# A change to a kernel

A Trainium2 kernel in raw Bass. Each change is traced through the code before it is run; then its result is given, and at the end why.

## The inputs

From the reference program:

~~~python
kernel_name = 'mk_decoder_postln_d4_seqx_r8_d5ea24'
~~~

The reference program's inputs, by name, type and shape:

~~~text
x: float32 [32, 64, 128]
ctx_1024: float32 [32, 64, 128]
mask_1x1xSxS2_bk0: bool [1, 1, 64, 64]
mask_Bx1x1xS2_ik0: int32 [32, 1, 1, 64]
mask_1x1xSxS2_ik0: int32 [1, 1, 64, 64]
L0_attn_wq: float32 [128, 128]
L0_attn_bq: float32 [128]
L0_attn_wk: float32 [128, 128]
L0_attn_bk: float32 [128]
L0_attn_wv: float32 [128, 128]
L0_attn_bv: float32 [128]
L0_attn_wo: float32 [128, 128]
L0_attn_bo: float32 [128]
L0_xattn_Wq_c: float32 [128, 128]
L0_xattn_bq_c: float32 [128]
L0_xattn_Wk_s: float32 [128, 128]
L0_xattn_bk_s: float32 [128]
L0_xattn_Wv_s: float32 [128, 128]
L0_xattn_bv_s: float32 [128]
L0_xattn_Wq_s: float32 [128, 128]
L0_xattn_bq_s: float32 [128]
L0_xattn_Wk_c: float32 [128, 128]
L0_xattn_bk_c: float32 [128]
L0_xattn_Wv_c: float32 [128, 128]
L0_xattn_bv_c: float32 [128]
L0_xattn_Wg: float32 [128, 256]
L0_xattn_bg: float32 [128]
L0_ffn_wqkv: float32 [2, 128, 1536]
L0_ffn_q_scale: float32 [2, 64]
L0_ffn_k_scale: float32 [2, 64]
L0_ffn_wo: float32 [2, 512, 128]
L0_ffn_ln_g: float32 [2, 128]
L0_ffn_ln_b: float32 [2, 128]
L0_ffn_w1: float32 [2, 128, 682]
L0_ffn_b1: float32 [2, 682]
L0_ffn_w2: float32 [2, 341, 128]
L0_ffn_b2: float32 [2, 128]
L1_attn_wq: float32 [1024, 128]
L1_attn_w_kv_down: float32 [64, 128]
L1_attn_w_k_up: float32 [1024, 64]
L1_attn_w_v_up: float32 [1024, 64]
L1_attn_wo: float32 [128, 1024]
L1_xattn_Wq: float32 [128, 128]
L1_xattn_Wk: float32 [128, 128]
L1_xattn_Wv: float32 [128, 128]
L1_xattn_Wo: float32 [128, 128]
L1_xattn_bo: float32 [128]
L1_ffn_Wr: float32 [8, 128]
L1_ffn_br: float32 [8]
L1_ffn_W1: float32 [8, 512, 128]
L1_ffn_b1: float32 [8, 512]
L1_ffn_W2: float32 [8, 128, 512]
L1_ffn_b2: float32 [8, 128]
L2_attn_Wq: float32 [128, 128]
L2_attn_bq: float32 [128]
L2_attn_Wk: float32 [128, 128]
L2_attn_bk: float32 [128]
L2_attn_Wv: float32 [128, 128]
L2_attn_bv: float32 [128]
L2_attn_Wo: float32 [128, 128]
L2_attn_bo: float32 [128]
L2_xattn_Wq: float32 [128, 128]
L2_xattn_bq: float32 [128]
L2_xattn_Wk: float32 [128, 128]
L2_xattn_bk: float32 [128]
L2_xattn_Wv: float32 [128, 128]
L2_xattn_bv: float32 [128]
L2_xattn_Wo: float32 [128, 128]
L2_xattn_bo: float32 [128]
L2_ffn_gate_w: float32 [128, 8]
L2_ffn_gate_b: float32 [8]
L2_ffn_w1: float32 [8, 128, 512]
L2_ffn_b1: float32 [8, 512]
L2_ffn_w2: float32 [8, 512, 128]
L2_ffn_b2: float32 [8, 128]
L3_attn_Wq: float32 [128, 128]
L3_attn_bq: float32 [128]
L3_attn_Wk: float32 [128, 128]
L3_attn_bk: float32 [128]
L3_attn_Wv: float32 [128, 128]
L3_attn_bv: float32 [128]
L3_attn_Wo: float32 [128, 128]
L3_attn_bo: float32 [128]
L3_attn_token_positions: int32 [256]
L3_xattn_Wq: float32 [128, 128]
L3_xattn_bq: float32 [128]
L3_xattn_Wk: float32 [128, 128]
L3_xattn_bk: float32 [128]
L3_xattn_Wv: float32 [128, 128]
L3_xattn_bv: float32 [128]
L3_ffn_kernel: bfloat16 [128, 128]
L3_ffn_input_scale: float32 [1]
L3_ffn_kernel_scale: float32 [1]
L3_ffn_bias: bfloat16 [128]
~~~

## The kernel

This version passes the check below. Parts that the changes do not touch are left out, as marked.

~~~python
from contextlib import ExitStack
import numpy as np
import concourse.bass as bass
from concourse import mybir
F32 = mybir.dt.float32
BF16 = mybir.dt.bfloat16
FP8 = mybir.dt.float8e4
U8 = mybir.dt.uint8
I32 = mybir.dt.int32
U32 = mybir.dt.uint32
ALU = mybir.AluOpType
ACT = mybir.ActivationFunctionType
X_AXIS = mybir.AxisListType.X
ds = bass.ds
P = 128
B, S, D = 32, 64, 128
TILES = B * S // P
SEQS = P // S
STREAMS = (0, 1)
# ... lines 20 to 50 left out
FIRES = {
# ... lines 52 to 56 left out
    "mixed": ATTN + (L0_CROSS,), "sums_inverted": ATTN + (L0_CROSS,), "heads_normal": ATTN + (L0_CROSS,),
    "heads_turned": (L0_CROSS,), "headsT_ready": WIDE + (L0_CROSS,), "y_ready": FINISHED,
# ... lines 59 to 84 left out
def program(nc, packs, dram, out):
    with ExitStack() as ctx:
        def sb(name, shape, dt=F32):
            return ctx.enter_context(nc.sbuf_tensor(name, shape, dt))
        def sem(name):
            return ctx.enter_context(nc.semaphore(name))
# ... lines 91 to 100 left out
        for early, late in LATE.items():
            first = 0
            for n in late:
                rows, cols = packs[n][0].shape
                weights[n] = weights[early][0:rows, first:first + cols]
                first += cols
        def part(pack, name):
            first, cols = packs[pack][1][name]
            return weights[pack][:, first:first + cols]
# ... lines 110 to 122 left out
        VALUES64 = SEQS * 8 * 2 * 64
        SCRATCH = 7 * BIG + VALUES64
        arena = sb("arena", [P, 2 * SCRATCH])
        def big(s, k, cols=1024):
            at0 = s * SCRATCH + k * BIG
            return arena[:, at0:at0 + cols]
# ... lines 129 to 158 left out
        ps = [ctx.enter_context(nc.psum_tensor(f"ps{s}", [P, 4, 512], F32)) for s in STREAMS]
        def bank(s, b, lo=0, hi=512):
            return ps[s][:, b, lo:hi]
        def pair(s, b):
            return ps[s][:, b:b + 2, :].rearrange("p a n -> p (a n)")
        signal = {n: sem(n) for n in FIRES}
# ... lines 165 to 200 left out
            def tile(self, s):
                return self.v + s
# ... lines 203 to 225 left out
                def tile(lag):
                    t = at_turn((lag - n + 1) // 2)
                    return [] if t is None else [(t, (n - lag) % 2)]
# ... lines 229 to 254 left out
        def mm(o, lhsT, rhs, start=True, stop=True):
            return nc.tensor.matmul(o, lhsT, rhs, start=start, stop=stop, skip_group_check=True)
# ... lines 257 to 271 left out
        def turn_x_act(t, s, shifted):
            t.wait("x_turned", s)
            if not shifted:
                nc.scalar.copy(xT[s][:, :], bank(s, 0, 0, P)).then_inc(signal["xT_ready"], 1)
                return
            nc.scalar.copy(shT[s][0:S, :], ps[s][0:S, 0, 0:P])
            up = shT[s][S:P, :].rearrange("p (b t) -> p b t", b=SEQS)
            nc.scalar.copy(up[:, :, 1:S], ps[s][S:P, 0, 0:P].rearrange("p (b t) -> p b t", b=SEQS)[:, :, 0:S - 1])\
# ... lines 280 to 284 left out
        def finish_vector(t, y, dst, ready="y_ready", outer=False, src=None):
            sum_vector(t, y, dst, ready, outer, src)
            if t.ph not in KEPT:
                norm_vector(t, dst)
        def sum_vector(t, y, dst, ready="y_ready", outer=False, src=None):
            kept = t.ph in KEPT
            src = src if src is not None else state
            for s in STREAMS:
                t.wait(ready, s)
# ... lines 294 to 328 left out
        def softmax_vector(t, heads, streams=STREAMS):
            half = heads // 2
            for s in streams:
                t.wait("scores_ready", s)
                sc = ps[s][:, 2:4, 0:half * S].rearrange("p a (h k) -> p a h k", h=half)
# ... lines 334 to 339 left out
        def exp_scalar(t, heads, scale, streams=STREAMS):
            n = heads * S
            for s in streams:
                t.wait("scores_shifted", s)
                nc.scalar.activation(probs(s)[:, 0:n], probs(s)[:, 0:n], ACT.Exp, scale=scale)\
                    .then_inc(signal["probs_ready"], 1)
        def probsT_scalar(t, heads, streams=STREAMS):
            n = heads * S
            for s in streams:
                t.wait("probs_turned", s)
                nc.scalar.copy(probsT(s)[:, 0:n], pair(s, 2)[:, 0:n]).then_inc(signal["probsT_ready"], 1)
        def turn_probs_pe(t, heads, streams=STREAMS, ready="probs_ready"):
            for s in streams:
                t.wait(ready, s)
                for j in range(heads // 2):
                    last = nc.tensor.transpose(pair(s, 2)[:, j * P:(j + 1) * P], probs(s)[:, j * P:(j + 1) * P], ident)
                last.then_inc(signal["probs_turned"], 1)
# ... lines 357 to 384 left out
        def narrow_pool(pool):
            def run(phases):
# ... lines 387 to 398 left out
                def spread_keys(t, s):
                    t.wait("qk_ready", s)
                    nc.gpsimd.tensor_tensor(
                        keys_wide(s).rearrange("p (b h t) -> p b h t", b=SEQS, h=8),
                        key8(s).rearrange("p (b t) -> p b t", b=SEQS).unsqueeze(2).broadcast_to([P, SEQS, 8, S]),
                        part("const", "own_head").unsqueeze(1).unsqueeze(3).broadcast_to([P, SEQS, 8, S]),
# ... lines 405 to 435 left out
        def narrow_tensor(pe):
            def run(phases):
# ... lines 438 to 441 left out
                def project(t, s):
                    ph, w = t.ph, PREFIX[t.ph]
                    src = cs[s] if ph in GIVEN_CTX else xT[s]
                    kinds = [("wq", xT[s]), ("wk", src)]
                    if ph in ROPED:
                        kinds += [("wq_swapped", xT[s]), ("wk_swapped", src)]
                    for n, (name, rhs) in enumerate(kinds):
                        last = mm(bank(s, 0, n * P, (n + 1) * P), part(w, name), rhs[:, :])
                    last.then_inc(signal["projected"], 1)
                def project_values(t, s):
                    ph, w = t.ph, PREFIX[t.ph]
                    src = cs[s] if ph in GIVEN_CTX else xT[s]
                    for par in range(2):
                        for b in range(SEQS):
                            last = mm(ps[s][par * S:(par + 1) * S, 0, b * S:(b + 1) * S],
                                      src[:, b * S:(b + 1) * S], part(w, "wv")[:, par * S:(par + 1) * S])
                    last.then_inc(signal["v_projected"], 1)
                def score(t, s):
# ... lines 460 to 468 left out
                    for half in range(2):
                        rows = slice(half * S, (half + 1) * S)
                        for b in range(SEQS):
                            last = mm(ps[s][b * S:(b + 1) * S, 2 + half, :], query8(s)[rows, b * S:(b + 1) * S],
                                      keys_wide(s)[rows, b * 512:(b + 1) * 512], start=not opened)
                    last.then_inc(signal["scores_ready"], 1)
                def mix(t, s):
                    t.wait("values_ready", s)
                    for b in range(SEQS):
                        for odd in range(2):
                            for g in range(4):
                                j = 2 * g + odd
                                mm(ps[s][32 * g:32 * (g + 1), 1, b * S:(b + 1) * S], values_of(s, b, j),
                                   probsT(s)[:, j * P + b * S:j * P + (b + 1) * S], start=odd == 0, stop=odd == 1)
                    for odd in range(2):
                        for g in range(4):
                            j = 2 * g + odd
                            last = mm(ps[s][32 * g:32 * (g + 1), 1, P:2 * P], sum_cols[:, odd, :],
                                      probsT(s)[:, j * P:(j + 1) * P], start=odd == 0, stop=odd == 1)
                    last.then_inc(signal["mixed"], 1)
                def body(tail, middle, front):
                    if middle and not tail:
                        pe.wait_ge(bias_kept, biases_kept(phases))
                    for s in STREAMS:
                        if tail:
                            tail.wait("probsT_ready", s)
                            mix(tail, s)
# ... lines 496 to 504 left out
                    for s in STREAMS:
                        if front:
                            front.wait("xT_ready", s)
                            project(front, s)
                        if middle:
                            turn_probs_pe(middle, H8, streams=(s,))
                        if s == 0 and tail:
                            for o in STREAMS:
                                tail.wait("heads_normal", o)
# ... lines 514 to 523 left out
                for k, ph in enumerate(phases):
# ... lines 525 to 527 left out
                    mm(o, ones_row[:, :], part("rows", row), start=ph in (L1_CROSS, L3_CROSS))\
# ... lines 529 to 537 left out
        def narrow_scalar(act):
            def run(phases):
# ... lines 540 to 542 left out
                def body(tail, middle, front):
                    if middle and not tail:
                        act.wait_ge(values_blank, narrow_runs(phases))
                    if middle:
                        for s in STREAMS:
# ... lines 548 to 550 left out
                            for par in range(2):
                                rows = slice(par * S, (par + 1) * S)
                                last = nc.scalar.copy(
                                    values8(s)[rows, :, :].rearrange("p x (o c) -> p x o c", o=2)
                                    [:, :, :, par * HD8:(par + 1) * HD8],
                                    ps[s][rows, 0, 0:P].rearrange("p (x o d) -> p x o d", x=8, o=2))
                            last.then_inc(signal["values_ready"], 1)
                    if middle:
                        exp_scalar(middle, H8, scale, streams=(0,))
# ... lines 560 to 562 left out
                    if middle:
                        exp_scalar(middle, H8, scale, streams=(1,))
# ... lines 565 to 573 left out
                for k, ph in enumerate(phases):
                    nc.scalar.copy(y_bias(k), bias_bank[:, k * P:(k + 1) * P]).then_inc(bias_kept, 1)
# ... lines 576 to 591 left out
        def narrow_vector(dve):
            def run(phases):
                for ph in phases:
                    dve.wait_ge(loaded[PREFIX[ph]], 16)
                def queries_and_keys(t, s):
                    ph, w = t.ph, PREFIX[t.ph]
                    t.wait("projected", s)
                    if ph in ROPED:
                        table = part("const", "rope8").rearrange("p (f t) -> p f t", f=2)
                        for n in range(4):
                            last = nc.vector.scalar_tensor_tensor(
                                out=roped(s)[:, n * P:(n + 1) * P].rearrange("p (b t) -> p b t", b=SEQS),
                                in0=bank(s, 0, n * P, (n + 1) * P).rearrange("p (b t) -> p b t", b=SEQS),
                                scalar=part(w, "bias")[:, n:n + 1],
                                in1=table[:, n // 2:n // 2 + 1, :].broadcast_to([P, SEQS, S]),
# ... lines 607 to 619 left out
                def normal_heads(t, s):
# ... lines 621 to 623 left out
                    nc.vector.tensor_tensor(outT[s][:, 0, :], bank(s, 1, 0, P), heads_out[s][:, :], ALU.mult)\
                        .then_inc(signal["heads_normal"], 1)
                def body(tail, middle, front):
                    for s in STREAMS:
                        if tail:
                            normal_heads(tail, s)
                        if middle:
                            softmax_vector(middle, H8, streams=(s,))
# ... lines 632 to 647 left out
        def queryT(s):
            return big(s, 3)
        def keyT(s):
            return big(s, 4)
        def headsT(s):
            return probsT(s)
        def values_plain(s):
            return probsT(s)[:, 512:1024].rearrange("p (b c d) -> p b c d", b=SEQS, c=4)
        def latent_keys(s):
            return big(s, 7, SEQS * S).rearrange("p (b l) -> p b l", b=SEQS)
# ... lines 658 to 665 left out
        def score_wide(t, s, heads, keys, swapped=()):
            half = heads // 2
            for k in range(2):
                mm(bank(s, 2 + k, 0, half * S), ident16[:, :],
                   causal16[:, :].unsqueeze(1).broadcast_to([P, half, S]), stop=False)
            for j in range(half):
                for par in range(2):
                    rows = slice(par * S, (par + 1) * S)
                    for b in range(SEQS):
                        cols = slice(j * P + b * S, j * P + (b + 1) * S)
                        at_head = j ^ 1 if b in swapped else j
                        last = mm(ps[s][b * S:(b + 1) * S, 2 + par, at_head * S:(at_head + 1) * S],
                                  queryT(s)[rows, cols], keys[rows, cols], start=False)
            last.then_inc(signal["scores_ready"], 1)
        def project_output(t, s, half, wo):
            for j in range(half):
                last = mm(bank(s, 3, 0, P), headsT(s)[:, j * P:(j + 1) * P],
                          wo[:, j * D:(j + 1) * D], start=(j == 0), stop=(j == half - 1))
            last.then_inc(signal["y_ready"], 1)
        def rope_wide(tables, x, straight, swapped):
            x, straight, swapped = (z.rearrange("p (n h d) -> p n h d", n=2, h=8) for z in (x, straight, swapped))
# ... lines 687 to 689 left out
            nc.vector.tensor_tensor(swapped[:, :, :, 0:32], x[:, :, :, 32:64], table(1, 0, 32), ALU.mult)
            return nc.vector.tensor_tensor(swapped[:, :, :, 32:64], x[:, :, :, 0:32], table(1, 32, 64), ALU.mult)
        def row_sums(t, s, heads):
            t.wait("probs_ready", s)
            nc.vector.reduce_sum(row_sum[s][:, 0:heads],
                                 probs(s)[:, 0:heads * S].rearrange("p (h k) -> p h k", h=heads), X_AXIS)\
                .then_inc(signal["sums_ready"], 1)
            t.wait("sums_ready", s)
            nc.vector.reciprocal(inv_sum[s][:, 0:heads], row_sum[s][:, 0:heads])\
                .then_inc(signal["sums_inverted"], 1)
# ... lines 700 to 704 left out
            t.wait("ln_mean", s)
            nc.vector.tensor_scalar(var_eps[s][:, :], moments[s][:, 1:2], EPS, None, ALU.add)\
                .then_inc(signal["ln_var"], 1)
        def norm_tile(t, s):
            t.wait("ln_rstd", s)
            nc.vector.tensor_scalar(tile_of(state, t, s), total[s][:, :],
                                    moments[s][:, 0:1], rstd[s][:, 0:1], ALU.subtract, ALU.mult)\
                .then_inc(tile_done, 1)
        def normal_probs(eng, t, s, heads):
            t.wait("sums_inverted", s)
            per_head = probs(s)[:, 0:heads * S].rearrange("p (h k) -> p h k", h=heads)
            eng.tensor_tensor(per_head, per_head, inv_sum[s][:, 0:heads].unsqueeze(2).broadcast_to([P, heads, S]),
                              ALU.mult).then_inc(signal["heads_normal"], 1)
        def f_pack(ph):
            return {F0_ATTN: "fa0", F1_ATTN: "fa1"}[ph]
        def f_pool(pool):
            def steps(ph):
                src = state if ph == F0_ATTN else inner
                def stage(t, s):
                    t.wait_before("x_turned", s, first="x_turned")
                    t.wait_phase_before(s)
                    stage_pool(t, s, src)
                def inverse_norms(t, s):
                    t.wait("norms_floor", s)
                    nc.gpsimd.tensor_tensor(inv_norm[s][:, :], sq_floor[s][:, :], minus_half[:, :], ALU.pow)\
                        .then_inc(signal["norms_inv"], 1)
                def rope_sum(t, s):
                    t.wait("q_parts", s)
                    nc.gpsimd.tensor_tensor(roped(s), roped(s), rope_swapped(s), ALU.add)\
                        .then_inc(signal["q_rotated"], 1)
# ... lines 735 to 743 stand in the diff
        def f_tensor(pe):
            def steps(ph):
                w = f_pack(ph)
                def turn_x(t, s):
                    t.wait_before("unit_ready", s, first="hnT_ready")
                    turn_x_pe(t, s)
                def project(t, s):
                    t.wait_before("values_ready", s, first="gelu_ready")
                    t.wait("xT_ready", s)
                    for k in range(2):
                        last = mm(bank(s, k), shT[s][:, :], part(w, "wqk")[:, k * 512:(k + 1) * 512])
                    last.then_inc(signal["q_projected"], 1)
                def project_values(t, s):
# ... lines 757 to 763 stand in the diff
                    t.wait_last(s)
                    t.wait("q_rotated", s)
# ... lines 766 to 802 stand in the diff
            def steps(ph):
                def turned_x(t, s):
                    t.wait_before("v_projected", s, first="h_turned")
                    turn_x_act(t, s, shifted=True)
                def square(t, s):
                    t.wait("q_projected", s)
                    nc.scalar.activation(squares(s), pair(s, 0), ACT.Square).then_inc(signal["squares"], 1)
                def queries(t, s):
                    t.wait("q_turned", s)
                    nc.scalar.copy(queryT(s), pair(s, 2)).then_inc(signal["qT_ready"], 1)
                def heads_mixed(t, s):
                    t.wait("mixed", s)
                    nc.scalar.copy(headsT(s)[:, 0:512], bank(s, 2)).then_inc(signal["headsT_ready"], 1)
                def values(t, s):
                    t.wait_before("mixed", s)
                    t.wait("v_projected", s)
# ... lines 819 to 838 stand in the diff
            def steps(ph):
                tables = rope_f[0 if ph == F0_ATTN else 1][:, :].rearrange("p (f n d) -> p f n d", f=2, n=2)
                src = state if ph == F0_ATTN else inner
                def norms(t, s):
                    t.wait("squares", s)
                    nc.vector.reduce_sum(sq_sum[s][:, :], squares(s).rearrange("p (h d) -> p h d", h=16),
                                         X_AXIS).then_inc(signal["norms_sq"], 1)
                    t.wait("norms_sq", s)
                    nc.vector.tensor_scalar(sq_floor[s][:, :], sq_sum[s][:, :], 1e-24, None, ALU.max)\
                        .then_inc(signal["norms_floor"], 1)
                def unit(t, s):
                    t.wait("norms_inv", s)
                    nc.vector.tensor_tensor(key_rotated(s).rearrange("p (h d) -> p h d", h=16),
                                            pair(s, 0).rearrange("p (h d) -> p h d", h=16),
                                            inv_norm[s][:, :].unsqueeze(2).broadcast_to([P, 16, 64]),
                                            ALU.mult).then_inc(signal["unit_ready"], 1)
                def rotate(t, s):
                    t.wait_before("q_turned", s)
                    t.wait("unit_ready", s)
                    rope_wide(tables, key_rotated(s), roped(s), rope_swapped(s)).then_inc(signal["q_parts"], 1)
                def add(t, s):
                    t.wait("y_ready", s)
# ... lines 861 to 879 stand in the diff
            def steps(ph):
                def stage(t, s):
                    t.wait_before("x_turned", s, first="x_turned")
                    t.wait_phase_before(s)
                    stage_pool(t, s, state)
                def query_sum(t, s):
                    t.wait("q_parts", s)
                    nc.gpsimd.tensor_tensor(roped(s), roped(s), rope_swapped(s), ALU.add)\
                        .then_inc(signal["q_rotated"], 1)
                def key_sum(t, s):
                    t.wait("k_parts", s)
                    nc.gpsimd.tensor_tensor(key_rotated(s), key_rotated(s), rope_swapped(s), ALU.add)\
                        .then_inc(signal["k_rotated"], 1)
                def norm_bias(t, s):
                    norm_pool(t, s)
                    t.wait("ln_rstd", s, alone=True)
                    nc.gpsimd.tensor_scalar(ln_bias[s][:, :], moments[s][:, 0:1], rstd[s][:, 0:1], -1.0,
                                            ALU.mult, ALU.mult).then_inc(signal["ln_bias"], 1)
                def step(tile):
                    for t, s in tile(0):
                        stage(t, s)
                    for t, s in tile(3):
                        normal_probs(nc.gpsimd, t, s, 16)
                    for t, s in tile(4):
                        norm_bias(t, s)
                    for t, s in tile(1):
                        key_sum(t, s)
                    for t, s in tile(0):
                        query_sum(t, s)
                return step
            return steps
        def l1_tensor(pe):
            def steps(ph):
                def turn_x(t, s):
                    t.wait_before("values_ready", s, first="hnT_ready")
                    turn_x_pe(t, s)
# ... lines 916 to 924 left out
                def project_keys(t, s):
                    t.wait("q_parts", s)
                    for k in range(2):
                        rows = slice(k * S, (k + 1) * S)
                        last = mm(bank(s, k), latentT[s][rows, :], part("a1", "k_up")[rows, k * 512:(k + 1) * 512])
                    last.then_inc(signal["k_projected"], 1)
                def turn_queries(t, s):
                    t.wait("q_rotated", s)
                    t.wait("k_parts", s)
                    turn_heads_pe(t, s, roped(s), "q_turned", first=0)
# ... lines 935 to 938 left out
                def project_latent(t, s):
                    t.wait("kT_ready", s, alone=True)
                    for b in range(SEQS):
                        for par in range(2):
                            last = mm(ps[s][par * S:(par + 1) * S, 0, b * S:(b + 1) * S],
                                      xT[s][:, b * S:(b + 1) * S], part("a1", "down")[:, 0:S])
                    last.then_inc(signal["v_projected"], 1)
                def score(t, s):
                    t.wait_before("res_sum", s, first="res_sum")
                    t.wait("kT_ready", s)
                    score_wide(t, s, 16, keyT(s), swapped=(1,))
                def mix(t, s):
                    t.wait("values_ready", s, alone=True)
                    t.wait("probsT_ready", s, alone=True)
                    probs_of = probsT(s).rearrange("p (c b q) -> p c b q", c=8, b=SEQS)
                    for par in range(2):
                        for b in range(SEQS):
                            rows = slice(par * S, (par + 1) * S)
                            turned = slice((par ^ b) * S, ((par ^ b) + 1) * S)
                            last = mm(ps[s][turned, 2 + b, :], latent_keys(s)[rows, b, :], probs_of[rows, :, b, :])
                    last.then_inc(signal["mixed"], 1)
                def output(t, s):
                    t.wait("headsT_ready", s)
                    project_output(t, s, 8, value_out())
                def step(tile):
                    for t, s in tile(0):
                        turn_x(t, s)
                    for t, s in tile(3):
                        turn_probs_pe(t, 16, streams=(s,), ready="heads_normal")
                    for t, s in tile(0):
                        compress(t, s)
                    for t, s in tile(1):
                        turn_queries(t, s)
                    for t, s in tile(0):
                        project_queries(t, s)
                    for t, s in tile(3):
                        mix(t, s)
# ... lines 976 to 986 left out
        def l1_scalar(act):
            def steps(ph):
                def turned_x(t, s):
                    t.wait_first("up_ready", s)
                    turn_x_act(t, s, shifted=False)
                def latent(t, s):
                    t.wait("latent_projected", s)
                    nc.scalar.copy(latentT[s], bank(s, 1, 0, P)).then_inc(signal["latent_ready"], 1)
                def queries(t, s):
                    t.wait("q_turned", s)
                    nc.scalar.copy(queryT(s), pair(s, 0)).then_inc(signal["qT_ready"], 1)
                def keys(t, s):
                    t.wait("k_turned", s)
                    nc.scalar.copy(keyT(s), pair(s, 0)).then_inc(signal["kT_ready"], 1)
                def values(t, s):
                    t.wait_before("mixed", s)
                    t.wait("v_projected", s)
                    nc.scalar.copy(latent_keys(s).rearrange("p b l -> p (b l)"), bank(s, 0, 0, P))\
                        .then_inc(signal["values_ready"], 1)
                def heads_mixed(t, s):
                    t.wait("mixed", s)
                    nc.scalar.copy(headsT(s).rearrange("p (c b q) -> p b c q", c=8, b=SEQS),
                                   ps[s][:, 2:4, :].rearrange("p b (c q) -> p b c q", c=8))\
                        .then_inc(signal["headsT_ready"], 1)
# ... lines 1011 to 1014 left out
                def step(tile):
                    for t, s in tile(0):
                        turned_x(t, s)
# ... lines 1018 to 1020 left out
                    for t, s in tile(3):
                        probsT_scalar(t, 16, streams=(s,))
                    for t, s in tile(1):
                        queries(t, s)
                    for t, s in tile(3):
                        heads_mixed(t, s)
                    for t, s in tile(2):
                        exp_scalar(t, 16, 0.125, streams=(s,))
# ... lines 1029 to 1033 left out
        def l1_vector(dve):
            def steps(ph):
# ... lines 1036 to 1051 left out
                def step(tile):
                    for t, s in tile(0):
                        rotate_queries(t, s)
                    for t, s in tile(2):
                        row_sums(t, s, 16)
# ... lines 1057 to 1061 left out
                    for t, s in tile(1):
                        softmax_vector(t, 16, streams=(s,))
# ... lines 1064 to 1111 left out
        def glu_tensor(pe):
            def steps(ph):
                w = glu_pack(ph)
                def turn_x(t, s):
                    t.wait_before("hnT_ready", s, first="unit_ready")
                    turn_x_pe(t, s)
# ... lines 1118 to 1125 left out
                def up(t, s):
# ... lines 1127 to 1129 left out
                    for side in range(2):
                        first = 0 if side else HID
                        for n, k in enumerate(HCH):
                            last = mm(ps[s][0:k, 1 + side, n * P:(n + 1) * P],
# ... lines 1134 to 1146 left out
                def step(tile):
                    for t, s in tile(0):
                        turn_x(t, s)
# ... lines 1150 to 1159 left out
        def glu_scalar(act):
            def steps(ph):
                w = glu_pack(ph)
                def turned_x(t, s):
                    t.wait_before("h_turned", s, first="v_projected")
                    turn_x_act(t, s, True)
# ... lines 1166 to 1171 left out
                def gelu(t, s):
                    t.wait("up_ready", s)
                    for n, k in enumerate(HCH):
                        last = nc.scalar.activation(gelu_out(s)[0:k, n * P:(n + 1) * P],
                                                    ps[s][0:k, 1, n * P:(n + 1) * P], ACT.Gelu,
                                                    bias=part(w, "b1")[0:k, 3 + n:4 + n])
                    last.then_inc(signal["gelu_ready"], 1)
                def step(tile):
                    for t, s in tile(0):
                        turned_x(t, s)
# ... lines 1182 to 1187 left out
        def glu_vector(dve):
            def steps(ph):
# ... lines 1190 to 1204 left out
                def gated(t, s):
                    t.wait_before("y_ready", s)
                    t.wait("gelu_ready", s)
                    for n, k in enumerate(HCH):
                        last = nc.vector.scalar_tensor_tensor(
                            out=gated_out(s)[0:k, n * P:(n + 1) * P], in0=ps[s][0:k, 2, n * P:(n + 1) * P],
# ... lines 1211 to 1247 left out
        def chain_tensor(pe):
            def run(phases):
                for n in ("fa0", "fg0", "fa1", "fg1", "a1"):
                    pe.wait_ge(loaded[n], 16)
                for c in range(8):
                    for par in range(2):
                        rows = slice(par * S, (par + 1) * S)
                        mm(pair(1, 0)[rows, c * D:(c + 1) * D], part("a1", "wv")[rows, c * S:(c + 1) * S],
                           part("a1", "wo")[rows, c * D:(c + 1) * D])
                for n, ph in enumerate(GLU):
                    last = mm(bank(1, 2, n * D, (n + 1) * D), ones_row[:, :], part("rows", glu_pack(ph) + "_b2"))
# ... lines 1259 to 1265 left out
        def chain_scalar(act):
            def run(phases):
# ... lines 1268 to 1270 left out
                nc.scalar.copy(value_out(), pair(1, 0))
                for n, ph in enumerate(GLU):
                    last = nc.scalar.copy(glu_bias(ph), bank(1, 2, n * D, (n + 1) * D))
# ... lines 1274 to 1285 left out
        def both_values(s):
            return big(s, 1, SEQS * 2 * D).rearrange("p (b w d) -> p b w d", b=SEQS, w=2)
# ... lines 1288 to 1297 left out
        def cross0_pool(pool):
            def steps(ph):
# ... lines 1300 to 1311 left out
                def paths_difference(t, s):
                    t.wait_before("res_sum", s)
                    t.wait("heads_normal", s)
# ... lines 1315 to 1329 left out
        def cross0_tensor(pe):
            def steps(ph):
# ... lines 1332 to 1334 left out
                for way, name in enumerate(("x0_bv_s", "x0_bv_c")):
                    last = mm(bank(0, 3, way * D, (way + 1) * D), ones_row[:, :], part("rows", name))
                last.then_inc(x0_bias_made, 1)
                pe.wait_ge(x0_bias_kept, 1)
                def turn_x(t, s):
                    t.wait_before("values_ready", s)
                    turn_x_pe(t, s)
                def project(t, s):
                    t.wait_before("qk_ready", s)
                    t.wait("xT_ready", s)
                    for n, (name, src) in enumerate((("wq_c", xT[s]), ("wk_s", cs[s]), ("wq_s", cs[s]),
                                                     ("wk_c", xT[s]))):
                        last = mm(bank(s, 1, n * P, (n + 1) * P), part("x0", name), src[:, :])
                    last.then_inc(signal["projected"], 1)
                def project_values(t, s):
                    for way, (name, src) in enumerate((("wv_s", cs[s]), ("wv_c", xT[s]))):
                        for b in range(SEQS):
                            last = mm(ps[s][way * S:(way + 1) * S, 0, (1 + b) * P:(2 + b) * P],
                                      src[:, b * S:(b + 1) * S], part("x0", name))
                    last.then_inc(signal["v_projected"], 1)
                def score(t, s):
                    t.wait_before("probsT_ready", s)
                    t.wait("qk_ready", s, alone=True)
                    for way in range(2):
                        for b in range(SEQS):
                            q, k = (both_qk(s)[:, (2 * way + n) * P + b * S:(2 * way + n) * P + (b + 1) * S]
                                    for n in range(2))
                            last = mm(ps[s][b * S:(b + 1) * S, 2, way * S:(way + 1) * S], q, k)
# ... lines 1363 to 1367 left out
                def mix(t, s):
                    t.wait_before("gate_exp", s)
                    t.wait("values_ready", s, alone=True)
                    t.wait("probsT_ready", s, alone=True)
                    for b in range(SEQS):
                        last = mm(ps[s][b * S:(b + 1) * S, 3, 0:2 * D], both_probsT(s)[:, b * S:(b + 1) * S],
                                  both_values(s)[:, b, :, :].rearrange("p w d -> p (w d)"))
                    last.then_inc(signal["mixed"], 1)
                def turn_mixed(t, s):
                    t.wait("heads_normal", s)
# ... lines 1378 to 1381 left out
                def gate_logits(t, s):
                    t.wait("headsT_ready", s)
                    for way in range(2):
                        mm(bank(s, 3, 0, P), outT[s][:, way, :], part("x0", f"wg{way}"), start=(way == 0), stop=False)
                    mm(bank(s, 3, 0, P), ones_row[:, :], part("rows", "x0_bg"), start=False)\
                        .then_inc(signal["y_ready"], 1)
                def step(tile):
                    for t, s in tile(0):
                        turn_x(t, s)
                    for t, s in tile(1):
                        turn_probs(t, s)
                    for t, s in tile(0):
                        project(t, s)
                    for t, s in tile(1):
                        mix(t, s)
# ... lines 1397 to 1406 left out
        def cross0_scalar(act):
            def steps(ph):
                act.wait_ge(x0_bias_made, 1)
                nc.scalar.copy(value_biases(), bank(0, 3, 0, 2 * D)).then_inc(x0_bias_kept, 1)
                def values(t, s):
                    t.wait_before("mixed", s)
                    t.wait("v_projected", s)
                    for way in range(2):
                        rows = slice(way * S, (way + 1) * S)
                        last = nc.scalar.copy(both_values(s)[rows, :, way, :],
                                              ps[s][rows, 0, P:3 * P].rearrange("p (b d) -> p b d", b=SEQS))
# ... lines 1418 to 1422 left out
                def turned(t, s):
                    t.wait("probs_turned", s)
                    nc.scalar.copy(both_probsT(s), bank(s, 2, P, 2 * P)).then_inc(signal["probsT_ready"], 1)
                def mixed_turned(t, s):
                    t.wait("heads_turned", s)
                    nc.scalar.copy(outT[s][:, :, :].rearrange("p w t -> p (w t)"), bank(s, 3, 2 * P, 4 * P))\
                        .then_inc(signal["headsT_ready"], 1)
# ... lines 1430 to 1454 left out
        def cross0_vector(dve):
            def steps(ph):
# ... lines 1457 to 1479 left out
                def normal_heads(t, s):
                    t.wait("mixed", s)
                    t.wait("sums_inverted", s)
                    for way in range(2):
                        cols = slice(way * D, (way + 1) * D)
                        last = nc.vector.scalar_tensor_tensor(
                            out=both_mixed(s)[:, cols], in0=bank(s, 3)[:, cols], scalar=inv_sum[s][:, way:way + 1],
                            in1=value_biases()[:, cols], op0=ALU.mult, op1=ALU.add)
                    last.then_inc(signal["heads_normal"], 1)
# ... lines 1489 to 1518 left out
        def carver():
            used = [0]
            def carve(cols, rows=P, dt=F32):
                words = cols if dt == F32 else -(-cols // (2 if dt == BF16 else 4))
                used[0] += words
                assert used[0] <= 2 * SCRATCH
                view = arena[0:rows, used[0] - words:used[0]]
# ... lines 1526 to 1568 left out
        m_onehotT = carve(TILES * P, rows=EXP)
# ... lines 1570 to 1621 left out
        def moe1_tensor(ph):
# ... lines 1623 to 1634 left out
            mm(bank(1, 3, 0, TILES * EXP), ones_row[:, :],
               part("rows", "m1_br").unsqueeze(1).broadcast_to([1, TILES, EXP]), stop=False)
# ... lines 1637 to 1659 left out
            for q in range(GROUPS):
                s, b = onehot_bank[q]
                for k in range(4):
                    t = 4 * q + k
                    last = nc.tensor.transpose(ps[s][0:EXP, b, k * P:(k + 1) * P],
# ... lines 1665 to 1710 left out
        def moe1_scalar(ph):
            act = scalar_engine
            for q in range(GROUPS):
                act.wait_ge(ms["m_turned"], X_TURNED + q + 1)
                nc.scalar.copy(m_xT[:, q * GT:(q + 1) * GT], bank(0, q)).then_inc(ms["m_turned_copy"], 1)
            for q, (s, b) in enumerate([(0, 1), (0, 2), (0, 3), (1, 0)]):
                act.wait_ge(ms["m_turned"], ONE_TURNED + q + 1)
                nc.scalar.copy(m_onehotT[:, q * GT:(q + 1) * GT], ps[s][0:EXP, b, :]).then_inc(ms["m_turned_copy"], 1)
            def turned(j):
                act.wait_ge(ms["m_turned"], ROWS_TURNED + j + 1)
                n = tiles_in(j) * P
                nc.scalar.copy(m_sortedT[j % 2][:, 0:n], bank(1, 1 + j % 2, 0, n)).then_inc(ms["m_turned_copy"], 1)
# ... lines 1723 to 1844 left out
        c_out, c_bias2 = carve(EXP * D, rows=CAP), carve(EXP * D, rows=CAP)
# ... lines 1846 to 1884 left out
        def moe2_tensor(ph):
# ... lines 1886 to 1893 left out
            mm(bank(1, 3, 0, TILES * EXP), ones_row[:, :],
               part("rows", "m2_bg").unsqueeze(1).broadcast_to([1, TILES, EXP]), stop=False)
# ... lines 1896 to 1933 left out
            def down(e):
                pe.wait_ge(cm["c_gelu"], e + 1)
                first = e * EXPERT_COLS + FF
                for f in range(FCH):
                    last = mm(ps[1][0:CAP, e // 4, (e % 4) * D:(e % 4 + 1) * D],
# ... lines 1939 to 1952 left out
        def moe2_scalar(ph):
            act = scalar_engine
            act.wait_ge(loaded["moe2"], 16)
            for q in range(GROUPS):
                act.wait_ge(cm["c_turned"], C_X + q + 1)
                nc.scalar.copy(c_xT[:, q * GT:(q + 1) * GT], bank(0, q)).then_inc(cm["c_turned_copy"], 1)
# ... lines 1959 to 1972 left out
        def moe2_vector(ph):
# ... lines 1974 to 2048 left out
            for half in range(2):
                dve.wait_ge(cm["c_down"], 4 * half + 4)
                nc.vector.tensor_tensor(c_out[:, half * GT:(half + 1) * GT], ps[1][0:CAP, half, :],
# ... lines 2052 to 2063 left out
        def fp_scratch(s):
            words = {}
            at0 = 0
            for name, cols, dt in (("x", GT, F32), ("x16", GT, BF16), ("half8", GT, FP8), ("small8", GT, FP8), ("mask", GT, U8),
# ... lines 2068 to 2070 left out
                n = cols * {F32: 4, BF16: 2, FP8: 1, U8: 1}[dt] // 4
# ... lines 2072 to 2118 left out
        def fp8_tensor(ph):
            pe = tensor_engine
            for g in range(GROUPS):
                f, turned = fp[g % 2], ps[g % 2][:, 0, :].bitcast(BF16)
# ... lines 2123 to 2133 left out
        def fp8_scalar(ph):
# ... lines 2135 to 2149 left out
            def turned_copy(g):
                act.wait_ge(fs["f_turned"], g + 1)
                nc.scalar.copy(fp[g % 2]["q_xT"], ps[g % 2][:, 0, :].bitcast(BF16)[:, 0:GT])\
# ... lines 2153 to 2255 left out
        def _(sp):
# ... lines 2257 to 2259 left out
            sp.dma_start(weights["rows"][:, :], packs["rows"][0]).then_inc(loaded["rows"], 16)
# ... lines 2261 to 2266 left out
            sp.dma_start(own_u8[:, :], dram["own"].unsqueeze(0).broadcast_to([SEQS, S, S])).then_inc(masks_loaded, 16)
            sp.dma_start(mask_int[:, :], dram["seq"].unsqueeze(0).broadcast_to([SEQS, S, S])).then_inc(masks_loaded, 16)
            for b in range(SEQS):
# ... lines 2270 to 2308 left out
        def _(pe):
            pe.wait_ge(loaded["const"], 16)
            pe.wait_ge(tables_ready, 1)
            pe.wait_ge(loaded["rows"], 16)
# ... lines 2313 to 2318 left out
        def _(act):
            act.wait_ge(warm_set, 1)
            nc.scalar.copy(warm[:, :], warm[:, :])
# ... lines 2322 to 2328 left out
        def _(dve):
# ... lines 2330 to 2336 left out
            for par in range(2):
                for odd in range(2):
                    first = odd * 16 + par * HD8
                    nc.vector.memset(sum_cols[par * S:(par + 1) * S, odd, first:first + HD8], 1.0)
# ... lines 2341 to 2368 left out
def alibi_table():
# ... lines 2370 to 2381 left out
    queries = np.concatenate([k[:, None] == q[None, :], np.ones((3, P)), np.tile(q[None, :], (3, 1))])
    return np.concatenate([table, queries], axis=1).astype(np.float32)
# ... lines 2384 to 2401 left out
def layout(i):
    swap = np.arange(D) ^ 1
    def narrow(wq, wk, wv, wo=None, bq=None, bk=None, bv=None, rope=False):
# ... lines 2405 to 2407 left out
        if bq is not None:
            out["bv"] = bv[:, None]
            rows = [bq, bk]
            if rope:
                out |= {"wq_swapped": wq[swap].T, "wk_swapped": wk[swap].T}
                rows += [bq[swap], bk[swap]]
            out["bias"] = np.stack(rows, axis=1)
# ... lines 2415 to 2420 left out
    packs["rows"] = {"a0_bo": i["L0_attn_bo"], "x0_bv_s": i["L0_xattn_bv_s"], "x0_bv_c": i["L0_xattn_bv_c"],
# ... lines 2422 to 2425 left out
    packs["rows"] = {n: a[None] for n, a in packs["rows"].items()}
# ... lines 2427 to 2467 left out
def kernel(**inputs):
# ... lines 2469 to 2490 left out
    dram["pads"] = declare("pads", i["mask_Bx1x1xS2_ik0"].reshape(TILES, SEQS, S))
# ... lines 2492 to 2498 left out
~~~

## The check

Each version is built for the chip and then run in the instruction-level simulator with its race detector on. The run must end, and the outputs must be finite and agree with the reference within bounds. A version can fail by a data race, a semaphore race, a deadlock, NaN or inf, wrong values, a read of memory that it has not written, or a refusal by the build. The simulator fills memory that was never written with NaN and refuses most reads of bytes that still belong to an earlier tile.

## Change 1, to the kernel above

~~~diff
--- before.py
+++ after.py
@@ -735,9 +735,11 @@
                 def step(tile):
                     for t, s in tile(0):
                         stage(t, s)
+                    for t, s in tile(4):
+                        normal_probs(nc.gpsimd, t, s, 8)
+                    for t, s in tile(1):
+                        inverse_norms(t, s)
                     for t, s in tile(2):
-                        inverse_norms(t, s)
-                    for t, s in tile(3):
                         rope_sum(t, s)
                 return step
             return steps
@@ -757,7 +759,8 @@
                     t.wait("unit_ready", s, alone=True)
                     for par in range(2):
                         for b in range(SEQS):
-                            last = mm(bank(s, 1)[par * S:(par + 1) * S, b * 4 * S:(b + 1) * 4 * S],
+                            rows = slice((par ^ b) * S, ((par ^ b) + 1) * S)
+                            last = mm(bank(s, 1)[rows, b * 4 * S:(b + 1) * 4 * S],
                                       shT[s][:, b * S:(b + 1) * S], part(w, "wv")[:, par * 4 * S:(par + 1) * 4 * S])
                     last.then_inc(signal["v_projected"], 1)
                 def turn_queries(t, s):
@@ -766,37 +769,37 @@
                     turn_heads_pe(t, s, roped(s), "q_turned", first=2)
                 def score(t, s):
                     t.wait("qT_ready", s)
-                    score_wide(t, s, 8, queryT(s)[:, 512:1024])
+                    score_wide(t, s, 8, queryT(s)[:, 512:1024], swapped=(1,))
                 def mix(t, s):
                     t.wait("values_ready", s, alone=True)
                     t.wait("probsT_ready", s, alone=True)
                     for c in range(4):
                         for b in range(SEQS):
                             for par in range(2):
-                                rows, cols = slice(par * S, (par + 1) * S), slice(c * P + b * S, c * P + (b + 1) * S)
-                                last = mm(bank(s, 2)[rows, cols], values_plain(s)[rows, b, c, :],
+                                rows, cols = slice((par ^ b) * S, ((par ^ b) + 1) * S), slice(c * P + b * S, c * P + (b + 1) * S)
+                                last = mm(bank(s, 2)[par * S:(par + 1) * S, cols], values_plain(s)[rows, b, c, :],
                                           probsT(s)[rows, cols])
                     last.then_inc(signal["mixed"], 1)
                 def output(t, s):
                     t.wait("headsT_ready", s)
                     project_output(t, s, 4, part(w, "wo"))
                 def step(tile):
-                    for t, s in tile(1):
-                        project(t, s)
-                    for t, s in tile(3):
-                        turn_queries(t, s)
+                    for t, s in tile(0):
+                        turn_x(t, s)
+                    for t, s in tile(4):
+                        turn_probs_pe(t, 8, streams=(s,), ready="heads_normal")
                     for t, s in tile(2):
                         project_values(t, s)
                     for t, s in tile(4):
-                        turn_probs_pe(t, 8, streams=(s,), ready="heads_normal")
+                        mix(t, s)
                     for t, s in tile(3):
                         score(t, s)
                     for t, s in tile(4):
-                        mix(t, s)
-                    for t, s in tile(0):
-                        turn_x(t, s)
-                    for t, s in tile(4):
                         output(t, s)
+                    for t, s in tile(0):
+                        project(t, s)
+                    for t, s in tile(2):
+                        turn_queries(t, s)
                 return step
             return steps
         def f_scalar(act):
@@ -819,20 +822,20 @@
                     nc.scalar.copy(values_plain(s).rearrange("p b c d -> p (b c d)"), bank(s, 1))\
                         .then_inc(signal["values_ready"], 1)
                 def step(tile):
-                    for t, s in tile(1):
-                        turned_x(t, s)
-                    for t, s in tile(4):
-                        exp_scalar(t, 8, 8.0, streams=(s,))
-                    for t, s in tile(1):
-                        square(t, s)
-                    for t, s in tile(3):
-                        queries(t, s)
                     for t, s in tile(4):
                         probsT_scalar(t, 8, streams=(s,))
+                    for t, s in tile(0):
+                        turned_x(t, s)
                     for t, s in tile(4):
                         heads_mixed(t, s)
                     for t, s in tile(2):
                         values(t, s)
+                    for t, s in tile(3):
+                        exp_scalar(t, 8, 8.0, streams=(s,))
+                    for t, s in tile(0):
+                        square(t, s)
+                    for t, s in tile(2):
+                        queries(t, s)
                 return step
             return steps
         def f_vector(dve):
@@ -861,19 +864,18 @@
                     nc.vector.tensor_tensor(tile_of(inner, t, s), tile_of(src, t, s), bank(s, 3, 0, P), ALU.add)\
                         .then_inc(tile_done, 1)
                 def step(tile):
-                    for t, s in tile(2):
-                        unit(t, s)
-                    for t, s in tile(4):
-                        row_sums(t, s, 8)
-                        normal_probs(nc.vector, t, s, 8)
-                    for t, s in tile(1):
-                        norms(t, s)
-                    for t, s in tile(2):
-                        rotate(t, s)
                     for t, s in tile(3):
                         softmax_vector(t, 8, streams=(s,))
                     for t, s in tile(4):
                         add(t, s)
+                    for t, s in tile(1):
+                        unit(t, s)
+                    for t, s in tile(3):
+                        row_sums(t, s, 8)
+                    for t, s in tile(0):
+                        norms(t, s)
+                    for t, s in tile(1):
+                        rotate(t, s)
                 return step
             return steps
         def l1_pool(pool):
~~~

### Trace

1. The diff, hunk by hunk.
 - f_pool: `normal_probs(nc.gpsimd, t, s, 8)` is added at lag 4, `inverse_norms` moves from 2 to 1, `rope_sum` from 3 to 2.
 - f_tensor `project_values`: output rows in bank 1 become `(par ^ b)`.
 - f_tensor `score`: gains `swapped=(1,)`. `mix` reads rows `par ^ b` and writes bank 2 rows `par`.
 - f_tensor `step`: order is now turn_x 0, turn_probs 4, project_values 2, mix 4, score 3, output 4, project 0, turn_queries 2.
 - f_scalar: probsT 4, turned_x 0, heads_mixed 4, values 2, exp 3, square 0, queries 2.
 - f_vector: softmax 3, add 4, unit 1, row_sums 3, norms 0, rotate 1. The vector `normal_probs` goes.

2. Index check of the swap. Does each head still meet its own values? `score_wide` has half=4. Head (j, par) lands in bank 2+par at position j for b=0 and j^1 for b=1. After the transposes, probsT chunk c, rows p, sequence b holds j = 2*(c%2) + (p^b). With b=0, c=0: rows 0 hold j=0 and rows 1 hold j=1. With b=1, c=0: rows 0 hold j=1 and rows 1 hold j=0. So rows p hold the old head of parity p^b. Values: weight half par goes to rows par^b, so rows r hold half r^b. `mix` for par=0, b=1 reads rows 1 of both, which is parity 0 in both, and writes output rows 0. For c=3, b=1, par=1 it reads rows 0, parity 1 in both, and writes rows 1. headsT keeps the old layout, so `wo` fits. The mask is one `causal16` for all heads, and row sums are per position and row, so they follow the swap. The index question closes.

3. PSUM tiling in `mix`. Bank 2, output rows 0-63 receive a matmul from row tile 0 (b=0) and from row tile 64 (b=1). Before the change each output half had one row tile. The Trainium skill's PSUM page says different row tiles writing one bank x quadrant at once collide on the chip. The writes are of disjoint columns (c*128+b*64), start=True each, with no accumulation, so bit clearing costs nothing. They sit on one queue, and the TensorE page has matmuls start and complete in program order. Whether the simulator's detector flags two row tiles on one queue is not shown; this remains an open risk.

4. Lags. `tile(lag)` at step n gives tile n-lag with stream (n-lag)%2. Lags 0, 2, 4 share a stream; 1 and 3 use the other. At n=0 only tile 0 runs: stage, turn_x, turned_x, project, square, norms. At n=1 tile 0 gets inverse_norms, unit, rotate. At n=2 it gets project_values, values, rope_sum, turn_queries, queries. At n=3: score, softmax, exp, row_sums. At n=4: normal_probs, turn_probs, probsT, mix, heads_mixed, output, add. In the drain the early lags are empty.

5. Deadlock at a middle step n. PE turn_x(n) needs unit_ready(n-2), from step n-1. turn_probs(n-4) needs pool's heads_normal, whose sums_inverted came at n-1. project_values needs that same unit. mix needs values (n-2's step) and scalar's first item probsT. score(n-3) needs qT_ready from n-1. output needs headsT, and scalar reaches it after turned_x(n), whose v_projected(n-2) was issued before mix. project(n) needs values_ready(n-2) and xT_ready(n), both already reachable. turn_queries(n-2) needs q_rotated, where pool stands behind inverse_norms(n-1), fed by norms(n-1) from step n-1. `wait_last` is unprinted; if it names the preceding tile's add, y_ready was issued earlier. Vector: softmax, add, unit(n-1) through pool, row_sums through exp, norms through square. No cycle appears.

6. Banks 0 and 1. Does turn_x(n) overwrite projections still read? `t.wait_before("unit_ready"...)` covers unit(n-2), and norms' squares came before. project(n) overwrites bank 1 values only after `wait_before("values_ready")`, and bank 0 only after xT_ready. project_values(n-2) overwrites bank 1 after its unit_ready. shT is rewritten only after `wait_before("v_projected")`. All ordered.

7. Banks 2 and 3. turn_probs(n-4) follows softmax through scores_shifted, exp, sums and heads_normal. mix follows the probsT copy. output waits headsT_ready and turns to bank 3, free since softmax. turn_queries follows output and so the bank 2 read; bank 3's reader, add, rests on the unprinted `wait_last`, with the same tile-to-predecessor distance as before. score follows qT_ready.

8. SBUF reuse. probs: softmax(n-2) at step n+1 comes after scores_ready, issued by PE after turn_probs(n-4), which itself waited for the pool's normalisation. inv_sum is rewritten only after probs_ready of the next tile, hence after that pool read. probsT's upper half: values(n-2) waits mixed(n-4). headsT is rewritten only after probs_turned of the next tile, which follows output on PE. sq_floor: norms(n) stands behind q_projected(n), values_ready(n-2), unit(n-2) and norms_inv(n-2). inv_norm is likewise. roped: rotate waits q_turned of its predecessor, which needed q_rotated. queryT: queries(n-2) follows turn_queries, after score(n-4) on PE. Closed.

9. Does `squares(s)` alias something whose lifetime moved? Its region is unprinted. If it shares probs, square(n) follows turn_probs(n-4) through q_projected, and norms(n) precedes softmax(n-2) at step n+1 on Vector. Overlap with rope_swapped or queryT was equally unguarded before. No printed line shows a new clash.

10. Pool operands: probs and inv_sum are SBUF, and multiplication in the same form is used by l1 with 16 heads. heads_normal still fires once per tile, and its only waiter in these phases is turn_probs. The incrementing engine changes, but each increment follows sums_inverted of its own tile, so counts stay in tile order.

11. Weighing. Head algebra closes, waits form no cycle and each moved read keeps a guard. The riskiest access is mix into `bank(s, 2)` from both row tiles; program order on TensorE with disjoint columns is what closes it, with a remaining chance that it is reported as a bank conflict. The second risk is unprinted wait_last and phase edges. The forecast is a pass.

Verdict before the run: it passes the check (chance of passing: 66 in 100).

### Result

The version failed with a data race.

~~~text
PsumBankConflict: PSUM bank conflict (core 0): PE WRITE(ps0) and the earlier PE WRITE(ps0) both use PSUM bank 2, partitions 0-31, and nothing orders them: the earlier instruction is PE instruction #1215 and engine PE is only synchronized with PE instructions through #1210. PSUM collision: two Tensor Engine matmuls from different row tiles (stationary operands at SBUF partitions 0 and 64, tiling mode 64x64) write the same PSUM bank quadrant (partitions 0-63 and 0-63) without ordering. The PE array runs different row tiles of one tiling mode concurrently; on trn2 this is NRT error 1004 (PSUM_COLLISION) at 4 or more fp32 columns per matmul and silently wrong sums at 1-2 columns.
Prior Instruction I-2700 :  PE Matmult out=[dt.float32@ps0_set+1024:[[2048, 64], [1, 64]]] in=[dt.float32@arena_set+6144:[[18432, 64], [1, 64]], dt.float32@arena_set+6656:[[18432, 64], [1, 64]]] start_tensor_calc=True stop_tensor_calc=True tile_size=(64, 64) tile_position=(0, 0) 
Current Instruction I-2702 :  PE Matmult out=[dt.float32@ps0_set+1088:[[2048, 64], [1, 64]]] in=[dt.float32@arena_set+1185856:[[18432, 64], [1, 64]], dt.float32@arena_set+1186560:[[18432, 64], [1, 64]]] start_tensor_calc=True stop_tensor_calc=True tile_size=(64, 64) tile_position=(64, 0) 
~~~

## Trying a fix

Step 3 found it: I-2700 is c=0, b=0, par=0 and I-2702 is c=0, b=1, par=0, at bank 2 columns 0 and 64. As in l1's `mix`, each sequence needs its own bank; `heads_mixed` must gather both.

~~~diff
--- before.py
+++ after.py
@@ -778,5 +778,5 @@
                             for par in range(2):
                                 rows, cols = slice((par ^ b) * S, ((par ^ b) + 1) * S), slice(c * P + b * S, c * P + (b + 1) * S)
-                                last = mm(bank(s, 2)[par * S:(par + 1) * S, cols], values_plain(s)[rows, b, c, :],
+                                last = mm(bank(s, 2 + b)[par * S:(par + 1) * S, c * S:(c + 1) * S], values_plain(s)[rows, b, c, :],
                                           probsT(s)[rows, cols])
                     last.then_inc(signal["mixed"], 1)
@@ -816,5 +816,7 @@
                 def heads_mixed(t, s):
                     t.wait("mixed", s)
-                    nc.scalar.copy(headsT(s)[:, 0:512], bank(s, 2)).then_inc(signal["headsT_ready"], 1)
+                    nc.scalar.copy(headsT(s)[:, 0:512].rearrange("p (c b q) -> p b c q", c=4, b=SEQS),
+                                   ps[s][:, 2:4, 0:4 * S].rearrange("p b (c q) -> p b c q", c=4))\
+                        .then_inc(signal["headsT_ready"], 1)
                 def values(t, s):
                     t.wait_before("mixed", s)
~~~

For fixed b, each output half in `bank(s, 2 + b)` now has one row tile. Each bank receives 4 * 64 = 256 columns, and the copy restores the old `headsT` order. The new risk is bank 3: its scores are read before `probsT_ready`, and `output` writes it only after `headsT_ready`. The unprinted `wait_last` and phase edges remain, and a second fault could have been hidden; a pass is likely. Chance of passing: 85 in 100.

The patched version passed the check.

The pass bears out the cause for the simulator's check; the patched version was not run on a chip. The patch cures the fault: it moves writes apart and adds no wait. It keeps the whole head swap and the new order of steps, and gives up only bank 3 of the stream, now occupied during `mix`. Both hunks depend on each other and were run together. No other printed loop needs the mend.

## Why change 1 failed

The deciding rule stands on the Trainium skill's PSUM page: different row tiles must not write one bank x quadrant at the same time, and software has to order them; disjoint columns do not help. Before the change, `par` chose both the operand rows and the output rows. A chip would be harmed too: each matmul has 64 fp32 columns, and the page measured error 1004 at 4 or more.

The trace in hindsight. Step 3 found the pair and cited the rule, then left it as an open risk. Step 11 closed it: "program order on TensorE with disjoint columns is what closes it". Neither closes it: the PSUM page asks for software synchronization between row tiles, and the TensorE page shows matmuls of different row groups starting about 4 ns apart, so matmuls that start and complete in order can still overlap. The printed passing code showed the pattern: `mix` in `l1_tensor`, with the same `par ^ b` turn, writes `2 + b`, one bank per sequence.

Step 3 also spoke of output rows 0-63 only; rows 64-127 have the same clash with the tiles exchanged. Step 7 checked bank 2 only against other stages, not inside `mix`. The head algebra in step 2 was right, and `project_values` is not affected, since its contraction uses all 128 partitions.

To carry over. When a change alters the operand partitions, the output partitions or the bank of matmuls that use part of the array, list row tile, bank and output quadrant for each matmul that can overlap another. Two matmuls from different row tiles of one tiling mode that write one bank x quadrant can collide, whatever the columns, unless something more than queue order keeps them apart in time.
